# Sharing the attention normalisation of the first five groups between ScalarE, GpSimd and VectorE, with a sign folded into the block mask and a new order of group steps

A Trainium2 kernel in raw Bass, reviewed for correctness before it was run.

## The reference

~~~python
import numpy as np
import jax
import jax.numpy as jnp
def _softmax(x, axis=-1):
    return jax.nn.softmax(x, axis=axis)
def _gelu(x):
    return jax.nn.gelu(x, approximate=True)
def _silu(x):
    return jax.nn.silu(x)
def _sigmoid(x):
    return jax.nn.sigmoid(x)
def _layernorm(x, axis=-1, eps=1e-05):
    m = jnp.mean(x, axis=axis, keepdims=True)
    v = jnp.var(x, axis=axis, keepdims=True)
    return (x - m) / jnp.sqrt(v + eps)
def _scatter_add(tgt, idx, src, axis=0):
    return tgt.at[idx].add(src)
def _segment_sum(src, seg, n):
    return jax.ops.segment_sum(src, seg, n)
kernel_name = 'mk_seq_postln_d1_jaxref_r8_e687d2'
def setup_inputs(seed: int=0):
    np.random.seed(seed)
    _w = jnp.asarray
    def _L0_attn_setup():
        import jax, jax.numpy as jnp
        import numpy as np
        DIM = 128
        HEADS = 16
        HEAD_DIM = DIM // HEADS
        FEAT = 32
        B, N = (4, 512)
        def _elu1(x):
            return jnp.where(x > 0, x + 1.0, jnp.exp(x))
        key = jax.random.key(seed)
        k_x, k_qkv, k_proj, k_wo, k_bo = jax.random.split(key, 5)
        x = jax.random.normal(k_x, (B, N, DIM), dtype=jnp.float32)
        w_qkv = jax.random.normal(k_qkv, (DIM, 3 * DIM), dtype=jnp.float32) * (1.0 / np.sqrt(DIM))
        proj_matrix = jax.random.normal(k_proj, (HEADS, HEAD_DIM, FEAT), dtype=jnp.float32) * (1.0 / np.sqrt(HEAD_DIM))
        w_out = jax.random.normal(k_wo, (DIM, DIM), dtype=jnp.float32) * (1.0 / np.sqrt(DIM))
        b_out = jax.random.normal(k_bo, (DIM,), dtype=jnp.float32) * 0.01
        return {'x': x, 'w_qkv': w_qkv, 'proj_matrix': proj_matrix, 'w_out': w_out, 'b_out': b_out}
    _L0_attn_in = _L0_attn_setup()
    def _L0_ffn_setup():
        import jax, jax.numpy as jnp
        import numpy as np
        B, S, H, F, E = (4, 256, 128, 512, 8)
        key = jax.random.key(seed)
        ks = jax.random.split(key, 8)
        s = 1.0 / np.sqrt(H)
        sf = 1.0 / np.sqrt(F)
        return {'x': jax.random.normal(ks[0], (B, S, H), jnp.float32), 'wr': jax.random.uniform(ks[1], (H, E), jnp.float32, -s, s), 'br': jax.random.uniform(ks[2], (E,), jnp.float32, -s, s), 'w1': jax.random.uniform(ks[3], (E, H, F), jnp.float32, -s, s), 'b1': jax.random.uniform(ks[4], (E, F), jnp.float32, -s, s), 'w2': jax.random.uniform(ks[5], (E, F, H), jnp.float32, -sf, sf), 'b2': jax.random.uniform(ks[6], (E, H), jnp.float32, -sf, sf)}
    _L0_ffn_in = _L0_ffn_setup()
    _d = {'L0_attn_x': _L0_attn_in['x'], 'L0_attn_w_qkv': _L0_attn_in['w_qkv'], 'L0_attn_proj_matrix': _L0_attn_in['proj_matrix'], 'L0_attn_w_out': _L0_attn_in['w_out'], 'L0_attn_b_out': _L0_attn_in['b_out'], 'L0_ffn_wr': _L0_ffn_in['wr'], 'L0_ffn_br': _L0_ffn_in['br'], 'L0_ffn_w1': _L0_ffn_in['w1'], 'L0_ffn_b1': _L0_ffn_in['b1'], 'L0_ffn_w2': _L0_ffn_in['w2'], 'L0_ffn_b2': _L0_ffn_in['b2']}
    _x0 = _d['L0_attn_x']
    _d['L0_attn_x'] = jax.random.normal(jax.random.fold_in(jax.random.key(seed), 1), (4, 1024, 128), dtype=_x0.dtype)
    del _x0
    return _d
def reference(L0_attn_x, L0_attn_w_qkv, L0_attn_proj_matrix, L0_attn_w_out, L0_attn_b_out, L0_ffn_wr, L0_ffn_br, L0_ffn_w1, L0_ffn_b1, L0_ffn_w2, L0_ffn_b2):
    def _L0_attn_ref(x, w_qkv, proj_matrix, w_out, b_out):
        import jax, jax.numpy as jnp
        import numpy as np
        DIM = 128
        HEADS = 16
        HEAD_DIM = DIM // HEADS
        FEAT = 32
        B, N = (4, 512)
        def _elu1(x):
            return jnp.where(x > 0, x + 1.0, jnp.exp(x))
        b, n, d = x.shape
        h, hd = (HEADS, HEAD_DIM)
        qkv = x @ w_qkv
        q, k, v = jnp.split(qkv, 3, axis=-1)
        to_heads = lambda t: t.reshape(b, n, h, hd).transpose(0, 2, 1, 3)
        q, k, v = (to_heads(q), to_heads(k), to_heads(v))
        q_proj = _elu1(jnp.einsum('bhnd,hdf->bhnf', q, proj_matrix))
        k_proj = _elu1(jnp.einsum('bhnd,hdf->bhnf', k, proj_matrix))
        kv = jnp.einsum('bhnf,bhnd->bhfd', k_proj, v)
        attn = jnp.einsum('bhnf,bhfd->bhnd', q_proj, kv)
        k_sum = k_proj.sum(axis=2)
        z = 1.0 / (jnp.einsum('bhnf,bhf->bhn', q_proj, k_sum) + 1e-08)
        attn = attn * z[..., None]
        out = attn.transpose(0, 2, 1, 3).reshape(b, n, d)
        return out @ w_out + b_out
    def _L0_ffn_ref(x, wr, br, w1, b1, w2, b2):
        import jax, jax.numpy as jnp
        import numpy as np
        B, S, H, F, E = (4, 256, 128, 512, 8)
        scores = jnp.einsum('bsh,he->bse', x, wr) + br
        expert_id = jnp.argmax(scores, axis=-1)
        h = jnp.einsum('bsh,ehf->ebsf', x, w1) + b1[:, None, None, :]
        h = jax.nn.gelu(h, approximate=False)
        y = jnp.einsum('ebsf,efh->ebsh', h, w2) + b2[:, None, None, :]
        one_hot = jax.nn.one_hot(expert_id, E, dtype=x.dtype)
        out = jnp.einsum('ebsh,bse->bsh', y, one_hot)
        return out
    x = L0_attn_x
    x = _layernorm(x + _L0_attn_ref(x, L0_attn_w_qkv, L0_attn_proj_matrix, L0_attn_w_out, L0_attn_b_out), axis=-1)
    x = _layernorm(x + _L0_ffn_ref(x, L0_ffn_wr, L0_ffn_br, L0_ffn_w1, L0_ffn_b1, L0_ffn_w2, L0_ffn_b2), axis=-1)
    return x
_drawn_inputs = setup_inputs
def setup_inputs(seed=0):
    import zlib
    import numpy as np
    out = dict(_drawn_inputs(seed))
    spreads = {}
    factors = {'L0_ffn_b1': 3.144}
    for name, (base, spread) in spreads.items():
        noise = np.random.default_rng([zlib.crc32(name.encode()), seed]).standard_normal(out[name].shape)
        drawn = base * np.exp(spread * noise) if base else spread * noise
        out[name] = jnp.asarray(drawn.astype(out[name].dtype))
    for name, factor in factors.items():
        out[name] = (out[name] * factor).astype(out[name].dtype)
    return out
~~~

## The kernel before

This version passed the check below.

Parts that the change does not touch are left out, as marked.

~~~python
from contextlib import ExitStack
import concourse.bass as bass
from concourse import mybir
F32 = mybir.dt.float32
F32R = mybir.dt.float32r
BF16 = mybir.dt.bfloat16
I32 = mybir.dt.int32
ALU = mybir.AluOpType
ACT = mybir.ActivationFunctionType
AX = mybir.AxisListType
ENG = mybir.EngineType
P = 128
LN_EPS = 1e-5
DEN_EPS = 1e-8
def build(nc, x, w_qkv, proj, w_out, b_out, wr, br, w1, b1, w2, b2, out):
    B, N, D = x.shape
    H, HD, F = proj.shape
    E, _, FF = w1.shape
    T = B * N // P
    TB = N // P
    GT = 4
    G = T // GT
    NF = H * F
    C = NF // P
    HC = H // C
    CD = HC * HD
    FC = FF // P
    NT = T + E - 1
    CAP = B * N + P
    RW = D + 4
    NO_TOKEN = 1 << 20
# ... lines 32 to 35 left out
    sorted_rows = nc.dram_tensor("sorted_rows", [E * CAP, RW], F32, kind="Internal").ap()
    ctx = ExitStack()
    with ctx:
        def sb(name, shape, dt=F32):
            return ctx.enter_context(nc.sbuf_tensor(name, shape, dt))
        def sem(name):
            return ctx.enter_context(nc.semaphore(name))
        pair = [ctx.enter_context(nc.psum_tensor(f"pair{i}", [P, 1024], F32)) for i in range(3)]
        bank = [pair[i // 2][:, (i % 2) * 512:(i % 2 + 1) * 512] for i in range(6)]
        bank += [ctx.enter_context(nc.psum_tensor(f"bank{i}", [P, 512], F32)) for i in range(6, 8)]
# ... lines 46 to 59 left out
        bout_score = sb("bout_score", [P, E])
        block_mask = sb("block_mask", [P, 2 * D])
        ones_kv = sb("ones_kv", [P, CD])
        den_eps = sb("den_eps", [P, 1])
        zero = sb("zero", [P, 1])
        minus_one = sb("minus_one", [P, 1])
        share = sb("share", [P, 1], BF16)
        wout_sb = sb("wout_sb", [P, D + E])
        bout_sb = sb("bout_sb", [P, D])
        wr_sb = sb("wr_sb", [P, E])
        br_sb = sb("br_sb", [P, E])
        WB = 6
        w1_slot = sb("w1_slot", [P, WB, FF])
        WX = FF + D + FC
        w2_sb = sb("w2_sb", [P, E * WX])
        w2_parts = w2_sb[:, :].rearrange("p (e x) -> p e x", e=E)
        b1_rows = sb("b1_rows", [E * FC, P])
        minus_half = sb("minus_half", [P, 6])
        apart = sb("apart", [P, 408])
        region = sb("region", [P, E])
        region_up = sb("region_up", [P, E])
        x_all = sb("x_all", [P, T, D])
        xT_all = sb("xT_all", [P, 2, T * P], F32R)
        KB = 4
        kfeat = sb("kfeat", [P, KB, NF])
        VB = 2 * GT
        ksum = sb("ksum", [P, 2, NF])
        vals = sb("vals", [P, VB, D + E])
        x_score = sb("x_score", [P, T, E])
        kvT = sb("kvT", [P, 2 * D])
        kv_diag = sb("kv_diag", [P, B * 2 * D])
        QB = 4
        XR = 4
        qexp = sb("qexp", [P, QB, 512])
        qfeat = sb("qfeat", [P, 2, C, 512])
        den_inv = sb("den_inv", [P, 2, 512])
        newton = sb("newton", [P, 512])
        attnT = sb("attnT", [P, 2, GT * P])
        res = sb("res", [P, 2, GT, D])
        stats = sb("stats", [P, GT, 6])
# ... lines 100 to 138 left out
        PR = 8
        PC = 3
        NPF = E * CAP // (P * PR * PC)
        assert NPF * P * PR * PC == E * CAP
        pad_rows = sb("pad_rows", [P, PR, RW])
        XS = 13
# ... lines 145 to 205 left out
        kvT_turned = sem("kvT_turned")
        kv_kept = sem("kv_kept")
        xb_done = sem("xb_done")
        q_pre = sem("q_pre")
        q_exp = sem("q_exp")
        q_done = sem("q_done")
        den_pre = sem("den_pre")
        attn_pre = sem("attn_pre")
        log_ready = sem("log_ready")
        inv_ready = sem("inv_ready")
        newton_ready = sem("newton_ready")
        rden_ready = sem("rden_ready")
        attnT_ready = sem("attnT_ready")
        out_pre = sem("out_pre")
        res_ready = sem("res_ready")
        stats_ready = sem("stats_ready")
        mv_ready = sem("mv_ready")
        ve_ready = sem("ve_ready")
        rstd_ready = sem("rstd_ready")
        shift_ready = sem("shift_ready")
        number_ready = sem("number_ready")
        x1_ready = sem("x1_ready")
        mid_ready = sem("mid_ready")
        scaled_ready = sem("scaled_ready")
        score_ready = sem("score_ready")
# ... lines 231 to 261 left out
        TAB_E, TAB_A, TAB_B, TAB_C = 8, 14, 33, 49
# ... lines 263 to 279 left out
        HALF = NF // 2
        UT, UB = T // 2, TB // 2
        def pair_sums(u):
            return u - (u + 1) // UB if u > 0 else 0
        def summed(u):
            return u % UB < UB - 1
# ... lines 286 to 288 left out
        kvT_part = [pair[i][:, HALF:512] for i in range(3)]
        kv_bank, xT_bank = bank[6], bank[7]
        def kvT_pair(b):
            return ((b + 1) * TB + 4) % 3 if b < B - 1 else 2
        kexp = qexp
        hT = qfeat[:, 0, 2:4, :]
        q_bank = [bank[7], bank[0], bank[1], bank[2]]
        num_bank, den_bank = bank[3], bank[6]
        o_tiles = pair[2][:, :].rearrange("p (a f) -> p a f", a=2)[:, :, 0:2 * (D + E)].rearrange("p a (i f) -> p a i f", i=2)
        def rank_slots(g):
            return bank[5 if g < G - 3 else 7][:, 384:384 + (GT + 1) * E]
        xs_bank, h_bank, y_bank = bank[0], [bank[1], bank[2]], [bank[3], bank[6], bank[4], bank[5]]
        GA, GB = 4, 6
        NA, NB = [-((E * (P - 1) - g * GT * P) // P) for g in (GA, GB)]
        assert NA < XS < NB < NT and (NT - XS) * RW <= T * D and (NB - XS) * RW <= 2 * GT * D
        BATCHES = [range(0, 6), range(29, 32), range(32, 34), range(34, 37)]
        ROOTS = [range(t, t + 4) for t in range(6, 26, 4)] + [range(26, 29)]
        ROOT_OF = {t: n for n, tiles in enumerate(ROOTS) for t in tiles}
        ROOT_STEPS = 12
        ROOT_FROM = {tiles[-1] + 1 + i: (n, 4 * i) for n, tiles in enumerate(ROOTS) for i in range(ROOT_STEPS // 4)}
        ALONE = BATCHES[-1][-1] + 1
        assert ALONE == NT - 2
        LAST_OF = {tiles[-1]: j for j, tiles in enumerate(BATCHES)}
        BATCH_OF = {t: j for j, tiles in enumerate(BATCHES) for t in tiles}
        LAST_ROWS = len(BATCHES[-1])
        MOST_ROWS = max(len(tiles) for tiles in BATCHES)
        NORMALISED_IN = {s: (s - 6,) for s in range(6, 28)}
        NORMALISED_IN |= {28: (22, 23), 29: (24,), 30: (25,), 31: (26,), 32: (27, 28), 33: (29, 30), 34: (31,), 35: (32, 33)}
        POWER_BEFORE = {27: 1, 30: 2, 34: 3}
        assert MOST_ROWS <= 6
        assert sorted(t for tiles in NORMALISED_IN.values() for t in tiles) == list(range(ALONE - LAST_ROWS))
        assert all(BATCHES[BATCH_OF[t]][-1] <= s if t in BATCH_OF else ROOTS[ROOT_OF[t]][-1] + 3 <= s
                   for s, tiles in NORMALISED_IN.items() for t in tiles)
        def row_slot(t):
# ... lines 323 to 391 left out
        def _(pool):
            g_ = nc.gpsimd
            g_.memset(ones_bf[:, :], 1.0)
            g_.memset(share[:, :], 1.0 / P).then_inc(ones_ready, 1)
            g_.memset(ident[:, :], 1.0).then_inc(zeroed, 1)
            g_.memset(head_mask[:, :], 1.0).then_inc(zeroed, 1)
            g_.memset(mean_of[:, :], 1.0 / D)
            g_.memset(zero[:, :], 0.0)
            g_.memset(minus_one[:, :], -1.0)
            g_.memset(den_eps[:, :], DEN_EPS)
            g_.memset(ln_eps[:, :], LN_EPS)
            pool.wait_ge(zeroed, 2)
            g_.affine_select(out=ident[:, :], in_=ident[:, :], compare_op=ALU.is_equal, fill=0.0, base=0,
                             pattern=[[-1, P]], channel_multiplier=1).then_inc(ident_ready, 1)
            g_.affine_select(out=head_mask[:, :], in_=head_mask[:, :], compare_op=ALU.is_ge, fill=0.0, base=0,
                             pattern=[[-HD, H]], channel_multiplier=1).then_inc(zeroed, 1)
            g_.memset(block_mask[:, :], 1.0).then_inc(zeroed, 1)
            g_.memset(before[:, :], 1.0).then_inc(zeroed, 1)
            pool.wait_ge(zeroed, 3)
            g_.affine_select(out=head_mask[:, :], in_=head_mask[:, :], compare_op=ALU.is_ge, fill=0.0, base=HD - 1,
                             pattern=[[HD, H]], channel_multiplier=-1).then_inc(mask_ready, 1)
            g_.memset(ones_kv[:, :], 1.0)
            g_.memset(onehot[:, :, :], 0.0)
            g_.memset(minus_half[:, :], -0.5)
            g_.memset(same_tile[:, :, :], 1.0).then_inc(zeroed, 1)
            g_.memset(ones_e[:, :], 1.0)
            g_.memset(tiles_end[:, :], 0.0)
            g_.memset(second_end[:, :], float(NA))
            pool.wait_ge(zeroed, 6)
            g_.memset(same_tile[:, :, 0:1], 0.0)
            g_.affine_select(out=before[:, :], in_=before[:, :], compare_op=ALU.is_gt, fill=0.0, base=0,
                             pattern=[[1, P]], channel_multiplier=-1)
            g_.affine_select(out=block_mask[:, :], in_=block_mask[:, :], compare_op=ALU.is_ge, fill=0.0, base=0,
                             pattern=[[0, 2 * C], [-F, HC], [0, HD]], channel_multiplier=1).then_inc(zeroed, 1)
            pool.wait_ge(zeroed, 7)
            g_.affine_select(out=block_mask[:, :], in_=block_mask[:, :], compare_op=ALU.is_ge, fill=0.0, base=F - 1,
                             pattern=[[0, 2 * C], [F, HC], [0, HD]], channel_multiplier=-1)
            g_.iota(region[:, :], pattern=[[CAP, E]], base=0, channel_multiplier=0, allow_small_or_imprecise_dtypes=True)
            g_.iota(next_row[:, :], pattern=[[CAP, E]], base=0, channel_multiplier=0, allow_small_or_imprecise_dtypes=True)
            g_.iota(tile_no[:, :], pattern=[[1, NT]], base=0, channel_multiplier=0, allow_small_or_imprecise_dtypes=True)
            g_.iota(region_up[:, :], pattern=[[CAP, E]], base=1 - P, channel_multiplier=0,
                    allow_small_or_imprecise_dtypes=True).then_inc(pool_consts, 1)
            g_.memset(pad_rows[:, :, :], 0.0).then_inc(zeroed, 1)
            pool.wait_ge(zeroed, 8)
            g_.iota(pad_rows[:, :, D:D + 1].bitcast(I32), pattern=[[0, PR], [0, 1]], base=NO_TOKEN, channel_multiplier=0).then_inc(pads_ready, 1)
            g_.memset(x1[:, :, :, :], 0.0).then_inc(zeroed, 1)
            def residual_base(g):
                tiles = slice(g * GT, (g + 1) * GT)
                pool.wait_ge(x_turned, (g + 1) * GT)
                g_.tensor_tensor(x_all[:, tiles, :], x_all[:, tiles, :],
                                 bout_sb[:, :].unsqueeze(1).to_broadcast([P, GT, D]), ALU.add).then_inc(xb_done, 1)
            def score_base(g):
                tiles = slice(g * GT, (g + 1) * GT)
                at = g * GT % VB
                pool.wait_ge(v_ready, (g + 1) * GT)
                pool.wait_ge(wout_ready, 2)
                g_.tensor_tensor(x_score[:, tiles, :], vals[:, at:at + GT, D:D + E],
                                 bout_score[:, :].unsqueeze(1).to_broadcast([P, GT, E]), ALU.add).then_inc(xw_ready, 1)
            def inverse_deviation(g):
                par = g % 2
                pool.wait_ge(ve_ready, g + 1)
                reach(pool, x1_ready, GT * (g - 1))
                g_.tensor_tensor(rstd[:, par, :], var_eps[:, par, :], minus_half[:, 0:GT], ALU.pow).then_inc(rstd_ready, 1)
            def token_numbers(g):
                ring = g % XR
                if g == 0:
                    pool.wait_ge(zeroed, 9)
                if g >= XR:
                    pool.wait_ge(scattered[ring], 16 * GT * (g // XR))
                g_.iota(x1[:, ring, :, D:D + 1].bitcast(I32), pattern=[[P, GT], [0, 1]], base=g * GT * P,
                        channel_multiplier=1).then_inc(number_ready, 1)
            def scatter(g, tiles):
                ring = g % XR
                pool.wait_ge(dest_ready, g + 1)
                pool.wait_ge(number_ready, g + 1)
                if g == 0:
                    pool.wait_ge(prefilled, 16 * NPF)
                for i in tiles:
                    pool.wait_ge(x1_ready, GT * g + i + 1)
                    g_.indirect_dma_start(out=sorted_rows, out_offset=bass.IndirectOffsetOnAxis(ap=dest[:, ring, i:i + 1], axis=0),
                                          in_=x1[:, ring, i, :], in_offset=None).then_inc(scattered[ring], 16)
                    if g >= G - 3 and (i < GT - 1 or g == G - 1):
                        keep_apart()
            def group_step(s):
                if 0 <= s - 4 < G:
                    scatter(s - 4, range(GT))
                if 0 <= s - 2 < G:
                    inverse_deviation(s - 2)
                    token_numbers(s - 2)
            last_token = pool.to_reg(B * N - 1)
            def inverse_deviations(j):
                at = slice(BATCHES[j][0], BATCHES[j][-1] + 1)
                pool.wait_ge(ve3_ready, j + 1)
                g_.tensor_tensor(rstd3[:, at], ve3[:, at], minus_half[:, 0:len(BATCHES[j])], ALU.pow).then_inc(rstd3_ready, 1)
            kept = [0]
            def keep_apart():
                reach(pool, apart_set, kept[0])
                g_.memset(apart[:, :], 0.0).then_inc(apart_set, 1)
                kept[0] += 1
            def store(t):
                pool.wait_ge(y_ready, t + 1)
                g_.indirect_dma_start(out=out_rows, out_offset=bass.IndirectOffsetOnAxis(ap=row_slot(t)[:, D:D + 1].bitcast(I32), axis=0),
                                      in_=row_slot(t)[:, 0:D], in_offset=None, bounds_check=last_token,
# ... lines 495 to 497 left out
            def pair_sum(u):
                n = pair_sums(u)
                pool.wait_ge(k_done, 2 * u + 2)
                reach(pool, ksum_added, n - 1)
                at = 2 * u % KB
                g_.tensor_tensor(ksum[:, n % 2, :], kfeat[:, at, :], kfeat[:, at + 1, :], ALU.add).then_inc(ksum_ready, 1)
            for u in range(UT):
                if summed(u):
                    pair_sum(u)
                if u % 2:
                    score_base(u // 2)
            pool.wait_ge(const_in, 16 * 2)
            for g in range(G):
                residual_base(g)
# ... lines 512 to 531 left out
        def _(pe):
# ... lines 533 to 588 left out
            def turn_kv(b):
                pe.wait_ge(kvT_kept, b + 1)
                pe.wait_ge(k_done, min((b + 1) * TB + 2, T))
                for a in range(2):
                    last = nc.tensor.transpose(kvT_part[kvT_pair(b)][:, a * P:(a + 1) * P], kvT[:, a * P:(a + 1) * P], ident[:, :])
# ... lines 594 to 600 left out
            def score_weights():
# ... lines 602 to 604 left out
                mm(bank[4][:, P + E:P + 2 * E], bout_col[:, :].to_broadcast([P, P]), wr_mid[:, :], start=True, stop=True).then_inc(wout_pre, 1)
            def q_chunk(g, k):
                n = g * C + k
                reach(pe, q_done, n - QB + 1)
# ... lines 609 to 617 left out
            for u in range(UT + 3):
# ... lines 619 to 629 left out
                if 0 <= u - 1 < UT:
# ... lines 631 to 635 left out
                    if u == UT:
                        q_chunk(0, 1)
                    add_kv(2 * u - 1)
            def attend_half(g, a, out, done):
                b = g * GT // TB
                for k in range(C):
                    heads = slice(k * CD, (k + 1) * CD)
                    at = (b * 2 + a) * D + k * CD
                    last = mm(out[heads, :], kv_diag[:, at:at + CD], qfeat[:, g % 2, k, :], start=True, stop=True, skip_group_check=True)
                last.then_inc(done, 1)
            def denominators(g):
                pe.wait_ge(q_done, C * (g + 1))
                pe.wait_ge(kv_kept, B)
                reach(pe, newton_ready, g)
                attend_half(g, 1, den_bank, den_pre)
            def numerators(g):
                reach(pe, attnT_ready, g)
                attend_half(g, 0, num_bank, attn_pre)
            def stay_awake(n, out):
                for _ in range(n):
                    mm(out, ones_bf[:, :], share[:, :].to_broadcast([P, 512]), start=True, stop=True)
            def project(g):
                pe.wait_ge(attnT_ready, g + 1)
                reach(pe, res_ready, g)
                reach(pe, mid_ready, g)
                for i in range(GT):
                    last = mm(o_tiles[:, i // 2, i % 2, :], attnT[:, g % 2, i * P:(i + 1) * P], wout_sb[:, :],
                              start=True, stop=True)
                last.then_inc(out_pre, 1)
# ... lines 665 to 668 left out
                if g < G - 3:
                    pe.wait_ge(mid_ready, g + 2)
                mm(rank_slots(g), before[:, :], onehot[:, :, :].rearrange("p i e -> p (i e)"), start=True, stop=False)
                for i in range(GT):
                    last = mm(rank_slots(g)[:, (i + 1) * E:(GT + 1) * E], ones_bf[:, :],
                              onehot[:, i:i + 1, :].to_broadcast([P, GT - i, E]), start=False, stop=(i == GT - 1))
                last.then_inc(rank_pre, 1)
            def group_step(s):
                if 0 < s < G:
                    q_chunk(s, 0)
                    q_chunk(s, 1)
                    q_chunk(s, 2)
                if 0 <= s - 2 < G:
                    project(s - 2)
                if 0 <= s - 1 < G:
                    denominators(s - 1)
                    numerators(s - 1)
                if s < G:
                    q_chunk(s, 3)
                if 0 <= s - 3 < G:
                    ranks(s - 3)
            w_at = {}
            def weights_of(t):
                w_at[t] = offset(pe, ENG.PE, w_tab, t, (E - 1) * WX)
                if t == 0:
                    pe.wait_ge(ffn_in, 16 * (FC + 1))
            def turn(t):
                pe.wait_ge(xs_loaded[t % XS], 16 * (t // XS + 1))
                reach(pe, xsT_ready, t)
                nc.tensor.transpose(xs_bank[:, 0:P], row_slot(t)[:, 0:D], ident[:, :]).then_inc(xs_turned, 1)
# ... lines 699 to 706 left out
            def down(t):
                if t == 0:
                    pe.wait_ge(attnT_ready, G)
                if t == 2:
                    pe.wait_ge(res_ready, G)
# ... lines 712 to 763 left out
        def _(act):
            a_ = nc.scalar
            a_.preload_act_table_set("natural_log_exp_and_others")
            act.wait_ge(w_turned, 2)
            a_.copy(wT[:, :, :].rearrange("p a b -> p (a b)"), bank[0][:, 0:2 * P]).then_inc(w_turn_kept, 1)
            act.wait_ge(ident_ready, 1)
            a_.copy(wkv_part[:, 0, NF:NF + D], wqkv_sb[:, 2 * D:3 * D]).then_inc(w_high, 1)
            def high_weights(part, of):
                a_.copy(part[:, 0, 0:NF], of).then_inc(w_high, 1)
            act.wait_ge(w_feat_pre, 1)
            high_weights(wkv_part, bank[2][:, :])
            def keep_xT(g):
                act.wait_ge(x_turned, (g + 1) * GT)
                a_.copy(xT_all[:, 0, g * 512:(g + 1) * 512], xT_bank[:, :]).then_inc(xT_high, 1)
            def exp_keys(t):
                act.wait_ge(kv_pre, t + 1)
                reach(act, k_done, t - 2)
                e = kexp[:, t % 3, :].rearrange("p (a f) -> p a f", a=2)
                if t % 2:
                    a_.activation(e, keys[t % 3], ACT.Relu, bias=zero[:, :], scale=-1.0).then_inc(k_neg, 1)
                    act.wait_ge(k_neg, t // 2 + 1)
                    a_.activation(kexp[:, t % 3, :], kexp[:, t % 3, :], ACT.Exp, bias=zero[:, :], scale=-1.0).then_inc(k_exp, 1)
                else:
                    a_.activation(e, keys[t % 3], ACT.Exp).then_inc(k_exp, 1)
            def keep_values(t):
                if t >= VB:
                    act.wait_ge(kv_added, t - VB + 1)
                    act.wait_ge(xw_ready, (t - VB) // GT + 1)
                a_.copy(vals[:, t % VB, :], values[t % 3]).then_inc(v_ready, 1)
            def keep_kvT(b):
                act.wait_ge(kv_added, (b + 1) * TB)
                reach(act, kvT_turned, b)
                a_.copy(kvT[:, :], kv_bank[:, 0:2 * P]).then_inc(kvT_kept, 1)
            def exp_q(g, k):
                n = g * C + k
                act.wait_ge(q_pre, n + 1)
                reach(act, q_done, n - QB + 1)
                if n in (0, 2, 3):
                    act.wait_ge(k_done, (T - 2, 0, T - 1, T)[n])
                a_.activation(qexp[:, (n + 2) % QB, :], q_bank[n % QB][:, :], ACT.Exp, bias=minus_one[:, :]).then_inc(q_exp, 1)
            keep_xT(0)
            act.wait_ge(w_feat_pre, 2)
            high_weights(wq_part, bank[5][:, :])
            act.wait_ge(wout_turned, 1)
            a_.copy(woutT[:, :], bank[4][:, 0:P]).then_inc(woutT_ready, 1)
            for u in range(UT + 2):
                if u == UT + 1:
                    exp_q(0, 0)
                    exp_q(0, 1)
                if u > UB and u % UB == 1:
                    keep_kvT(u // UB - 1)
                if 0 <= u < UT:
                    for t in (2 * u, 2 * u + 1):
                        exp_keys(t)
                        keep_values(t)
                if u % 2 == 0 and u // 2 + 1 < G:
                    keep_xT(u // 2 + 1)
            def inverse(g):
                act.wait_ge(den_pre, g + 1)
                reach(act, rden_ready, g - 1)
                a_.activation(den_inv[:, g % 2, :], den_bank[:, :], ACT.Ln, bias=den_eps[:, :]).then_inc(log_ready, 1)
                act.wait_ge(log_ready, g + 1)
                a_.activation(den_inv[:, g % 2, :], den_inv[:, g % 2, :], ACT.Exp, bias=zero[:, :], scale=-1.0).then_inc(inv_ready, 1)
            def layer_norm(g, tiles=range(GT)):
                par = g % 2
                act.wait_ge(shift_ready, g + 1)
                act.wait_ge(number_ready, g + 1)
                for i in tiles:
                    a_.activation(x1[:, g % XR, i, 0:D], res[:, par, i, :], ACT.Identity,
                                  bias=shift[:, par, i:i + 1], scale=rstd[:, par, i:i + 1]).then_inc(x1_ready, 1)
            def group_step(s):
                if 0 < s < G:
                    exp_q(s, 0)
                    exp_q(s, 1)
                if s < G:
                    exp_q(s, 2)
                if 0 <= s - 3 < G:
                    layer_norm(s - 3)
                if 0 <= s - 1 < G:
                    inverse(s - 1)
                if s < G:
                    exp_q(s, 3)
            w_at = {}
            def keep_rows(t):
                act.wait_ge(xs_turned, t + 1)
                reach(act, hid_pre, t - 1)
                a_.copy(xsT[:, t % 2, :], xs_bank[:, 0:P]).then_inc(xsT_ready, 1)
                w_at[t] = offset(act, ENG.Activation, w_tab, t, (E - 1) * WX)
            def gelu(t):
                if t == 0:
                    act.wait_ge(b1_ready, 1)
                    act.wait_ge(attn_pre, G)
                reach(act, y_pre, t - 1)
                act.wait_ge(hid_pre, t + 1)
                for k in range(FC):
                    a_.activation(hT[:, t % 2, k * P:(k + 1) * P], h_bank[t % 2][:, k * P:(k + 1) * P], ACT.Gelu,
                                  bias=w2_sb[:, bass.ds(w_at[t] + (FF + D + k), 1)]).then_inc(hT_ready, 1)
            def tile_step(s):
# ... lines 862 to 887 left out
            def inverse_deviation(n, tiles):
                at = slice(tiles[0] - ALONE, tiles[-1] + 1 - ALONE)
                act.wait_ge(mv3_ready, tiles[-1] + 1)
                a_.activation(log3[:, at], mv3[:, tiles[0]:tiles[-1] + 1, 1], ACT.Ln, bias=ln_eps[:, :]).then_inc(log3_ready, 1)
                act.wait_ge(log3_ready, n + 1)
                a_.activation(inv3[:, at], log3[:, at], ACT.Exp, bias=zero[:, :], scale=-0.5).then_inc(inv3_ready, 1)
            inverse_deviation(0, (NT - 2,))
            inverse_deviation(1, (NT - 1,))
        @block.vector
        def _(dve):
# ... lines 898 to 903 left out
            v.tensor_tensor(wkv_part[:, 1, NF:NF + D], wqkv_sb[:, 2 * D:3 * D], wkv_part[:, 0, NF:NF + D].bitcast(F32),
                            ALU.subtract).then_inc(w_low, 1)
            def low_weights(part, of):
                v.tensor_tensor(part[:, 1, 0:NF], of, part[:, 0, 0:NF].bitcast(F32), ALU.subtract).then_inc(w_low, 1)
            dve.wait_ge(w_high, 2)
            low_weights(wkv_part, bank[2][:, :])
            dve.wait_ge(wr_mean, 1)
            v.tensor_tensor(wr_mid[:, :], wr_sb[:, :], bank[3][:, 0:E], ALU.subtract).then_inc(wr_mid_ready, 1)
            dve.wait_ge(wr_mid_ready, 1)
            v.tensor_copy(wkv_part[:, 0, NF + D:NF + D + E], wr_mid[:, :]).then_inc(wr_high, 1)
            dve.wait_ge(wr_high, 1)
            v.tensor_tensor(wkv_part[:, 1, NF + D:NF + D + E], wr_mid[:, :], wkv_part[:, 0, NF + D:NF + D + E].bitcast(F32),
                            ALU.subtract).then_inc(wr_low, 1)
            def low_part(g):
                cols = slice(g * 512, (g + 1) * 512)
                dve.wait_ge(xT_high, g + 1)
                v.tensor_tensor(xT_all[:, 1, cols], xT_bank[:, :], xT_all[:, 0, cols].bitcast(F32),
                                ALU.subtract).then_inc(xT_low, 1)
            def features(t):
                e, f, k = [a.rearrange("p (a f) -> p a f", a=2) if a is not keys[t % 3] else a
                           for a in (kexp[:, t % 3, :], kfeat[:, t % KB, :], keys[t % 3])]
                dve.wait_ge(k_exp, t + 1)
                if t % 2 == 0:
                    v.tensor_scalar(kexp[:, t % 3, :], kexp[:, t % 3, :], 1.0, None, ALU.min).then_inc(k_min, 1)
                    dve.wait_ge(k_min, t // 2 + 1)
                if t > TB and t % TB == 4:
# ... lines 930 to 958 left out
            def q_features(g, k):
                n = g * C + k
                dve.wait_ge(q_exp, n + 1)
                reach(dve, attn_pre, g - 1)
                v.scalar_tensor_tensor(qfeat[:, g % 2, k, :], q_bank[n % QB][:, :], 1.0, qexp[:, (n + 2) % QB, :],
                                       ALU.max, ALU.min).then_inc(q_done, 1)
            q_features(0, 0)
            q_features(0, 1)
            keep_kv(B - 1)
            def newton_first(g):
                dve.wait_ge(inv_ready, g + 1)
                v.scalar_tensor_tensor(newton[:, :], den_bank[:, :], DEN_EPS, den_inv[:, g % 2, :],
                                       ALU.add, ALU.mult).then_inc(newton_ready, 1)
            def newton_second(g):
                dve.wait_ge(newton_ready, g + 1)
                v.scalar_tensor_tensor(newton[:, :], newton[:, :], 2.0, den_inv[:, g % 2, :],
                                       ALU.subtract, ALU.mult).then_inc(rden_ready, 1)
            def normalise(g):
                dve.wait_ge(rden_ready, g + 1)
                dve.wait_ge(attn_pre, g + 1)
                reach(dve, out_pre, g - 1)
                v.scalar_tensor_tensor(attnT[:, g % 2, :], num_bank[:, :], -1.0, newton[:, :],
                                       ALU.mult, ALU.mult).then_inc(attnT_ready, 1)
            def add_x(g):
                dve.wait_ge(out_pre, g + 1)
                dve.wait_ge(xb_done, g + 1)
                reach(dve, x1_ready, GT * (g - 1))
                v.tensor_tensor(res[:, g % 2, :, :].rearrange("p (a i) d -> p a i d", a=2), o_tiles[:, :, :, 0:D],
                                x_all[:, g * GT:(g + 1) * GT, :].rearrange("p (a i) d -> p a i d", a=2), ALU.add).then_inc(res_ready, 1)
            def add_x_score(g):
                dve.wait_ge(xw_ready, g + 1)
                v.tensor_tensor(mid_score[:, g % 2, :, :].rearrange("p (a i) d -> p a i d", a=2), o_tiles[:, :, :, D:D + E],
                                x_score[:, g * GT:(g + 1) * GT, :].rearrange("p (a i) d -> p a i d", a=2),
                                ALU.add).then_inc(mid_ready, 1)
            def statistics(g, i):
# ... lines 994 to 1047 left out
                ring = g % XR
                dve.wait_ge(pick_ready, g + 1)
                if g >= XR:
                    dve.wait_ge(scattered[ring], 16 * GT * (g // XR))
                with nc.allow_low_precision(reason="row numbers are exact integers"):
                    v.tensor_reduce(dest[:, ring, :], row_pick[:, :, :], AX.X, ALU.add).then_inc(dest_ready, 1)
            def group_step(s):
                attn, route = 0 <= s - 2 < G, 0 <= s - 3 < G
                if attn:
                    newton_first(s - 2)
                if s > 3:
                    rows(s - 4)
                if attn:
                    newton_second(s - 2)
                if route:
                    scale_scores(s - 3)
                if attn:
                    normalise(s - 2)
                if route:
                    shift_of(s - 3)
                if s:
                    q_features(s - 1, 3)
                if route:
                    bias_scores(s - 3)
                if s:
                    q_features(s, 0)
                if route:
                    best_score(s - 3)
                if s:
                    q_features(s, 1)
                if route:
                    is_best(s - 3)
                q_features(s, 2)
                if route:
                    count_best(s - 3)
                if attn:
                    add_x(s - 2)
                if route:
                    choose(s - 3)
                if attn:
                    add_x_score(s - 2)
                    for i in range(GT):
# ... lines 1090 to 1105 left out
            def used_rows(start):
                tab().tensor_tensor(used_i[:, :], next_row[0:1, :], start[0:1, :], ALU.subtract).then_inc(tab_step, 1)
            def used_tiles():
                tab().tensor_scalar(tiles_i[:, :], used_i[:, :], P.bit_length() - 1, None, ALU.arith_shift_right).then_inc(tab_step, 1)
# ... lines 1110 to 1168 left out
            def normalise_tile(t):
# ... lines 1170 to 1172 left out
                else:
                    dve.wait_ge(rstd3_ready, BATCH_OF[t] + 1)
                v.tensor_scalar(row, row, mv3[:, t, 0:1], rstd3[:, t:t + 1], ALU.subtract, ALU.mult).then_inc(y_ready, 1)
            def normalise_tiles(s):
                for t in NORMALISED_IN.get(s, ()):
# ... lines 1178 to 1215 left out
            q_features(7, 0)
            tab().tensor_scalar(tiles_end[:, :], tiles_end[:, :], float(NA), None, ALU.min).then_inc(tab_step, 1)
            best_score(4)
            q_features(7, 1)
# ... lines 1220 to 1226 left out
            add_x(5)
            tab().tensor_tensor(first_tiles[:, :], tiles_end[:, 1:E + 1], tiles_end[:, 0:E], ALU.subtract).then_inc(tab_step, 1)
            choose(4)
            add_x_score(5)
# ... lines 1231 to 1285 left out
            bias_scores(6)
            tab().tensor_tensor(left[:, :], tiles_f[:, :], first_tiles[:, :], ALU.subtract).then_inc(tab_step, 1)
            add_x(7)
            best_score(6)
            add_x_score(7)
            tab().tensor_tensor_scan(second_end[:, 1:E + 1], ones_e[:, :], left[:, :], float(NA), ALU.mult, ALU.add).then_inc(tab_step, 1)
            statistics(7, 0)
            tab().tensor_scalar(second_end[:, :], second_end[:, :], float(NB), None, ALU.min).then_inc(tab_step, 1)
            is_best(6)
            statistics(7, 1)
            ends_passed(second_end, second, NB - NA)
            count_best(6)
            statistics(7, 2)
            tab().tensor_tensor(second_tiles[:, :], second_end[:, 1:E + 1], second_end[:, 0:E], ALU.subtract).then_inc(tab_step, 1)
            choose(6)
            statistics(7, 3)
            tab().tensor_tensor(both_tiles[:, :], first_tiles[:, :], second_tiles[:, :], ALU.add).then_inc(tab_step, 1)
            moments(7, 0)
            moments(7, 1)
            tab().tensor_tensor(kept[:, :], both_tiles[:, 0:E - 1], first_tiles[:, 1:E], ALU.subtract).then_inc(tab_step, 1)
            moments(7, 2)
            moments(7, 3)
# ... lines 1308 to 1371 left out
            normalise_tiles(6)
            tab().tensor_tensor(left[:, :], tiles_f[:, :], both_tiles[:, :], ALU.subtract).then_inc(tab_step, 1)
            weights_of(8)
            add_row(7)
            tab().tensor_tensor_scan(tiles_end[:, 1:E + 1], ones_e[:, :], left[:, :], float(NB), ALU.mult, ALU.add).then_inc(tab_step, 1)
            add_bias(8)
            tab().tensor_tensor(kept[:, :], tiles_f[:, 0:E - 1], both_tiles[:, 1:E], ALU.subtract).then_inc(tab_step, 1)
            row_statistics(7)
            tab().tensor_scalar(jump[:, :], kept[:, :], -float(P), float(CAP), ALU.mult, ALU.add).then_inc(tab_step, 1)
# ... lines 1381 to 1417 left out
            def normalise_alone(t, n):
                row = row_slot(t)[:, 0:D]
                dve.wait_ge(root_step, 3 * n + 3)
                v.tensor_scalar(row, row, mv3[:, t, 0:1], rstd3[:, t:t + 1], ALU.subtract, ALU.mult).then_inc(y_ready, 1)
            last = BATCHES[-1]
            add_row(NT - 2)
# ... lines 1424 to 1441 left out
_INS = ['L0_attn_x', 'L0_attn_w_qkv', 'L0_attn_proj_matrix', 'L0_attn_w_out', 'L0_attn_b_out', 'L0_ffn_wr',
        'L0_ffn_br', 'L0_ffn_w1', 'L0_ffn_b1', 'L0_ffn_w2', 'L0_ffn_b2']
_OUTS = [((4, 1024, 128), 'float32')]
def kernel(**inputs):
# ... lines 1446 to 1451 left out
    for name in _INS:
        a = _np.ascontiguousarray(inputs[name])
        arrays[f"in_{name}_dram"] = a
        args.append(nc.dram_tensor(f"in_{name}_dram", a.shape, _mybir.dt.from_np(a.dtype), kind="ExternalInput").ap())
    for i, (shape, dtype) in enumerate(_OUTS):
        dt = _mybir.dt.from_np(_np.dtype(dtype))
        args.append(nc.dram_tensor(f"out_{i}_dram", shape, dt, kind="ExternalOutput").ap())
# ... lines 1459 to 1463 left out
~~~

## The change

The change takes work off VectorE in the attention phase. For the first `G - 3` groups, ScalarE copies the numerators out of PSUM into `num_sb`, GpSimd multiplies them by the approximate inverse denominator, and VectorE finishes the Newton correction and the product in one instruction. The numerator half of `block_mask` becomes -1, so `(newton - 2) * num_sb` has the right sign. With the numerator bank freed by the copy, PE issues its fourth query chunk before the projection, and VectorE runs its query features ahead of `normalise`.

~~~diff
--- before.py
+++ after.py
@@ -74,8 +74,9 @@
         w2_sb = sb("w2_sb", [P, E * WX])
         w2_parts = w2_sb[:, :].rearrange("p (e x) -> p e x", e=E)
         b1_rows = sb("b1_rows", [E * FC, P])
         minus_half = sb("minus_half", [P, 6])
+        num_sb = sb("num_sb", [P, 512])
         apart = sb("apart", [P, 408])
         region = sb("region", [P, E])
         region_up = sb("region_up", [P, E])
         x_all = sb("x_all", [P, T, D])
@@ -214,8 +215,9 @@
         log_ready = sem("log_ready")
         inv_ready = sem("inv_ready")
         newton_ready = sem("newton_ready")
         rden_ready = sem("rden_ready")
+        num_kept = sem("num_kept")
         attnT_ready = sem("attnT_ready")
         out_pre = sem("out_pre")
         res_ready = sem("res_ready")
         stats_ready = sem("stats_ready")
@@ -297,8 +299,9 @@
         o_tiles = pair[2][:, :].rearrange("p (a f) -> p a f", a=2)[:, :, 0:2 * (D + E)].rearrange("p a (i f) -> p a i f", i=2)
         def rank_slots(g):
             return bank[5 if g < G - 3 else 7][:, 384:384 + (GT + 1) * E]
         xs_bank, h_bank, y_bank = bank[0], [bank[1], bank[2]], [bank[3], bank[6], bank[4], bank[5]]
+        POOL_GROUPS = G - 3
         GA, GB = 4, 6
         NA, NB = [-((E * (P - 1) - g * GT * P) // P) for g in (GA, GB)]
         assert NA < XS < NB < NT and (NT - XS) * RW <= T * D and (NB - XS) * RW <= 2 * GT * D
         BATCHES = [range(0, 6), range(29, 32), range(32, 34), range(34, 37)]
@@ -404,9 +407,10 @@
             g_.affine_select(out=ident[:, :], in_=ident[:, :], compare_op=ALU.is_equal, fill=0.0, base=0,
                              pattern=[[-1, P]], channel_multiplier=1).then_inc(ident_ready, 1)
             g_.affine_select(out=head_mask[:, :], in_=head_mask[:, :], compare_op=ALU.is_ge, fill=0.0, base=0,
                              pattern=[[-HD, H]], channel_multiplier=1).then_inc(zeroed, 1)
-            g_.memset(block_mask[:, :], 1.0).then_inc(zeroed, 1)
+            g_.memset(block_mask[:, 0:D], -1.0)
+            g_.memset(block_mask[:, D:2 * D], 1.0).then_inc(zeroed, 1)
             g_.memset(before[:, :], 1.0).then_inc(zeroed, 1)
             pool.wait_ge(zeroed, 3)
             g_.affine_select(out=head_mask[:, :], in_=head_mask[:, :], compare_op=ALU.is_ge, fill=0.0, base=HD - 1,
                              pattern=[[HD, H]], channel_multiplier=-1).then_inc(mask_ready, 1)
@@ -451,8 +455,12 @@
                 par = g % 2
                 pool.wait_ge(ve_ready, g + 1)
                 reach(pool, x1_ready, GT * (g - 1))
                 g_.tensor_tensor(rstd[:, par, :], var_eps[:, par, :], minus_half[:, 0:GT], ALU.pow).then_inc(rstd_ready, 1)
+            def numerators_times_inverse(g):
+                pool.wait_ge(inv_ready, g + 1)
+                pool.wait_ge(num_kept, g + 1)
+                g_.tensor_tensor(num_sb[:, :], num_sb[:, :], den_inv[:, g % 2, :], ALU.mult).then_inc(rden_ready, 1)
             def token_numbers(g):
                 ring = g % XR
                 if g == 0:
                     pool.wait_ge(zeroed, 9)
@@ -472,8 +480,10 @@
                                           in_=x1[:, ring, i, :], in_offset=None).then_inc(scattered[ring], 16)
                     if g >= G - 3 and (i < GT - 1 or g == G - 1):
                         keep_apart()
             def group_step(s):
+                if 0 <= s - 2 < POOL_GROUPS:
+                    numerators_times_inverse(s - 2)
                 if 0 <= s - 4 < G:
                     scatter(s - 4, range(GT))
                 if 0 <= s - 2 < G:
                     inverse_deviation(s - 2)
@@ -648,9 +658,11 @@
                 pe.wait_ge(kv_kept, B)
                 reach(pe, newton_ready, g)
                 attend_half(g, 1, den_bank, den_pre)
             def numerators(g):
-                reach(pe, attnT_ready, g)
+                if g > POOL_GROUPS:
+                    pe.wait_ge(attnT_ready, g)
+                reach(pe, num_kept, min(g, POOL_GROUPS))
                 attend_half(g, 0, num_bank, attn_pre)
             def stay_awake(n, out):
                 for _ in range(n):
                     mm(out, ones_bf[:, :], share[:, :].to_broadcast([P, 512]), start=True, stop=True)
@@ -677,14 +689,16 @@
                 if 0 < s < G:
                     q_chunk(s, 0)
                     q_chunk(s, 1)
                     q_chunk(s, 2)
+                if 0 <= s - 2 < POOL_GROUPS:
+                    q_chunk(s, 3)
                 if 0 <= s - 2 < G:
                     project(s - 2)
                 if 0 <= s - 1 < G:
                     denominators(s - 1)
                     numerators(s - 1)
-                if s < G:
+                if s < G and not 0 <= s - 2 < POOL_GROUPS:
                     q_chunk(s, 3)
                 if 0 <= s - 3 < G:
                     ranks(s - 3)
             w_at = {}
@@ -820,11 +834,16 @@
                     keep_xT(u // 2 + 1)
             def inverse(g):
                 act.wait_ge(den_pre, g + 1)
                 reach(act, rden_ready, g - 1)
+                reach(act, newton_ready, g - 1)
                 a_.activation(den_inv[:, g % 2, :], den_bank[:, :], ACT.Ln, bias=den_eps[:, :]).then_inc(log_ready, 1)
                 act.wait_ge(log_ready, g + 1)
                 a_.activation(den_inv[:, g % 2, :], den_inv[:, g % 2, :], ACT.Exp, bias=zero[:, :], scale=-1.0).then_inc(inv_ready, 1)
+            def keep_numerators(g):
+                act.wait_ge(attn_pre, g + 1)
+                reach(act, attnT_ready, g)
+                a_.copy(num_sb[:, :], num_bank[:, :]).then_inc(num_kept, 1)
             def layer_norm(g, tiles=range(GT)):
                 par = g % 2
                 act.wait_ge(shift_ready, g + 1)
                 act.wait_ge(number_ready, g + 1)
@@ -840,8 +859,10 @@
                 if 0 <= s - 3 < G:
                     layer_norm(s - 3)
                 if 0 <= s - 1 < G:
                     inverse(s - 1)
+                if 0 <= s - 1 < POOL_GROUPS:
+                    keep_numerators(s - 1)
                 if s < G:
                     exp_q(s, 3)
             w_at = {}
             def keep_rows(t):
@@ -976,10 +997,15 @@
             def normalise(g):
                 dve.wait_ge(rden_ready, g + 1)
                 dve.wait_ge(attn_pre, g + 1)
                 reach(dve, out_pre, g - 1)
-                v.scalar_tensor_tensor(attnT[:, g % 2, :], num_bank[:, :], -1.0, newton[:, :],
-                                       ALU.mult, ALU.mult).then_inc(attnT_ready, 1)
+                if g < POOL_GROUPS:
+                    dve.wait_ge(newton_ready, g + 1)
+                    v.scalar_tensor_tensor(attnT[:, g % 2, :], newton[:, :], 2.0, num_sb[:, :],
+                                           ALU.subtract, ALU.mult).then_inc(attnT_ready, 1)
+                else:
+                    v.scalar_tensor_tensor(attnT[:, g % 2, :], num_bank[:, :], 1.0, newton[:, :],
+                                           ALU.mult, ALU.mult).then_inc(attnT_ready, 1)
             def add_x(g):
                 dve.wait_ge(out_pre, g + 1)
                 dve.wait_ge(xb_done, g + 1)
                 reach(dve, x1_ready, GT * (g - 1))
@@ -1056,22 +1082,19 @@
                 if attn:
                     newton_first(s - 2)
                 if s > 3:
                     rows(s - 4)
-                if attn:
-                    newton_second(s - 2)
                 if route:
                     scale_scores(s - 3)
-                if attn:
-                    normalise(s - 2)
-                if route:
                     shift_of(s - 3)
                 if s:
                     q_features(s - 1, 3)
                 if route:
                     bias_scores(s - 3)
                 if s:
                     q_features(s, 0)
+                if attn:
+                    normalise(s - 2)
                 if route:
                     best_score(s - 3)
                 if s:
                     q_features(s, 1)
~~~

## The check

The check is the build for the chip, then a run in the instruction-level simulator with its race detector on. The run must end, and the outputs must be finite and agree with the reference within bounds. The ways it can end:

A. it passes
B. a data race: two accesses to the same memory (SBUF, PSUM or DRAM) that nothing orders, a PSUM bank conflict among them
C. a semaphore race: a wait that different increments can meet, or an increment or clear that is not ordered with a wait and can change what the wait sees
D. deadlock or hang: instructions wait on each other for ever, whether the build finds the cycle, the simulator stops, or the run times out
E. NaN or inf turns up in an output or on the way
F. wrong values: finite, but they differ from the reference by more than the check allows
G. a read of memory that was never written or still holds another tile's data, or an access out of bounds
H. the build refuses the kernel: no space, an operand or instruction that the hardware rules do not allow, or a check of the builder such as low-precision accumulation
I. the chip stops the program with an error

## The review, before the run

With these shapes T=32, G=8, C=4 and `POOL_GROUPS`=5. The VectorE tail shown starts at step 7 (`q_features(7, 0)`, `add_x(5)`, `choose(4)`). So `group_step` there should cover s=0..6, which is `normalise` for groups 0..4. That matches `POOL_GROUPS`, and groups 5..7 keep `newton_second` in the unchanged tail.

**Sign.** `kv_diag` takes numerators at a=0, and the mask is -1 on columns 0:D.
- Groups below 5 compute (den·inv − 2)·(−num·inv) = num·inv·(2 − den·inv).
- Later groups compute (−num)·(den·inv − 2)·inv, the same value, and the factor in `normalise` changed from -1.0 to 1.0.
- The code of `keep_kv` is hidden. A product with `block_mask` is assumed.

**`block_mask` setup.** The first memset has no increment, but the second half's increment follows it on the same engine. `ones_bf` before `share` already relies on that pattern. The `zeroed` counts stay 4, 5, 6, 7.

**`num_sb`, one buffer.**
- ScalarE writes group g after `reach(act, attnT_ready, g)`, so `normalise(g-1)` has read it.
- GpSimd updates it in place after `num_kept` ≥ g+1 and `inv_ready` ≥ g+1.
- VectorE reads it after `rden_ready` ≥ g+1. All three hand-overs are closed.

**`num_bank` (bank 3).**
- `numerators(1..5)` wait for `num_kept` ≥ g, the copy of group g-1.
- Group 5 waits for 5, and group 4's copy is the last.
- Groups 6 and 7 wait for `attnT_ready` ≥ g, because `normalise(5)` and `normalise(6)` read the bank itself.
- The ScalarE read follows `attn_pre`. No bank conflict appears.

**`den_inv`, two slots.** For groups 0 to 4 its readers outside `inverse` are now `newton_first` and the GpSimd product; for groups 5 to 7 they are `newton_first` and `newton_second`. `inverse(g)` waits for both `rden_ready` and the added `newton_ready` at g-1, which covers group g-2. `inverse(7)` needs `rden_ready` 6, which is `newton_second(5)`.

**`rden_ready` has two incrementing engines.** GpSimd makes increments 1..5 and VectorE 6..8. `normalise(4)` waits for 5 on VectorE before `newton_second(5)` runs, so the order is fixed and no wait can be met by the wrong increment.

**`newton`.** With `newton_second` gone from the loop, `normalise` now waits for `newton_ready` itself. That closes the same-engine read after write. The next `newton_first` waits for `inv_ready`, which in the group steps follows PE's `denominators` and, ahead of that, `project`'s wait for this group's `attnT_ready`, so `normalise` has read it.

**Moved query chunk.** For s=2..6, `q_chunk(s, 3)` needs `q_done` ≥ 4s, which is `q_features(s-1, 3)`.
- VectorE now issues that ahead of `normalise(s-2)`. In the old order PE would have waited for a feature behind a `normalise` that does not depend on it.
- Bank 2 is free by then, and the `q_pre` order is unchanged.

**Deadlock, step s.**
- GpSimd's product s-2 needs the copy from ScalarE step s-1.
- `normalise(s-2)` needs that product and `exp_q(s, 0)`, which opens ScalarE step s.
- PE's `project(s-2)` follows, then the denominators and numerators s-1, then ScalarE's `inverse(s-1)` and copy s-1, then `exp_q(s, 3)`.
- `q_features(s, 3)` is only wanted at step s+1.
- GpSimd's step s-1 needs VectorE step s-1 only. No cycle exists.

**Lost indirect ordering.** `shift_of` no longer follows the waits in `normalise`. However, `newton_first(s-2)` waits for `inv_ready` s-1, which on ScalarE follows `layer_norm(s-4)`. The old `shift` slot is therefore already read. The reads of the rank slots in bank 5 for group s-4 still precede `normalise(s-2)`, so PE's projection into bank 5 stays behind them.

**Build.** `num_sb` adds 2 KiB per partition. The visible tensors, with estimates for the hidden ones, come to about 185 KiB of the roughly 208 KiB that the Trainium skill's SBUF page calls usable. One semaphore is added. GpSimd touches only SBUF operands.

The least trusted place is `rden_ready`, incremented by two engines, together with the unseen start of the VectorE tail.

A 88%, B 3%, C 2%, D 2%, E 0.5%, F 2%, G 0.5%, H 1.5%, I 0.5%

Forecast: A

## The result

The version passed the check. It also gave the right result on a Trainium2 chip.

## An earlier try

An earlier version of this change failed with a data race:

~~~text
RaceCondition: Single-core race (core 0)
READ(newton) without proper synchronization with prior op WRITE(newton) which is DVE instruction #78, but this READ is only synchronized with DVE instructions through #75.
Prior Instruction I-6143 : DVE TensorScalarPtr wait:S[inv_ready]>=1 out=[dt.float32@newton_set:[[512, 128], [1, 512]]] in=[dt.float32@bank6_set:[[512, 128], [1, 512]], 0.00000001, dt.float32@den_inv_set:[[1024, 128], [1, 512]]] op0=AluOpType.add reverse0=False op1=AluOpType.mult reverse1=False apply_transpose=False is_tensor_scalar_addr=False is_scalar_tensor_tensor=True is_tensor_tensor_scan=False negate_second_output=False  update:S[newton_ready]++1
Current Instruction I-6151 : DVE TensorScalarPtr wait:S[attn_pre]>=1 out=[dt.float32@attnT_set:[[1024, 128], [1, 512]]] in=[dt.float32@newton_set:[[512, 128], [1, 512]], 2, dt.float32@num_sb_set:[[512, 128], [1, 512]]] op0=AluOpType.subtract reverse0=False op1=AluOpType.mult reverse1=False apply_transpose=False is_tensor_scalar_addr=False is_scalar_tensor_tensor=True is_tensor_tensor_scan=False negate_second_output=False  update:S[attnT_ready]++1
~~~

From that version to this one:

~~~diff
--- before.py
+++ after.py
@@ -993,18 +993,19 @@
             def newton_second(g):
                 dve.wait_ge(newton_ready, g + 1)
                 v.scalar_tensor_tensor(newton[:, :], newton[:, :], 2.0, den_inv[:, g % 2, :],
                                        ALU.subtract, ALU.mult).then_inc(rden_ready, 1)
             def normalise(g):
                 dve.wait_ge(rden_ready, g + 1)
                 dve.wait_ge(attn_pre, g + 1)
                 reach(dve, out_pre, g - 1)
                 if g < POOL_GROUPS:
+                    dve.wait_ge(newton_ready, g + 1)
                     v.scalar_tensor_tensor(attnT[:, g % 2, :], newton[:, :], 2.0, num_sb[:, :],
                                            ALU.subtract, ALU.mult).then_inc(attnT_ready, 1)
                 else:
                     v.scalar_tensor_tensor(attnT[:, g % 2, :], num_bank[:, :], 1.0, newton[:, :],
                                            ALU.mult, ALU.mult).then_inc(attnT_ready, 1)
             def add_x(g):
                 dve.wait_ge(out_pre, g + 1)
                 dve.wait_ge(xb_done, g + 1)
                 reach(dve, x1_ready, GT * (g - 1))
~~~

## Which parts matter

Each of these was run through the same check:

- the change without its part at lines 827 to 844 (from `def layer_norm(g, tiles=range(GT)):`) of the kernel before: deadlocked ("DeadlockException: Deadlock detected! / simulate(): machine quiescent with 26 timeline(s) still parked — deadlock: /   core 0 I-1996: parked on DeviceAcquire { device: Engine { engine: PE, component: WAIT_STAGE }, role: OTHER, parts: DeviceParts { mask: 65535, mode: 0 } }")
- the change without its part at lines 980 to 1074 (from `v.scalar_tensor_tensor(attnT[:, g % 2, :], num_bank[:, :], -1.0, newto`) of the kernel before: failed with a semaphore race ("SemaphoreRace: DVE (I-6147) waits for semaphore $168 rden_ready >= 1, which can be met by Pool (I-908) (incremented it to 1) and also by DVE (I-6145) (incremented it to 2): on hardware the wait may pass after either.")

## Why

Three runs decide most of this; the rest is read from the code.

**Newton read after write on VectorE.** `newton_first(g)` writes `newton`, and `normalise(g)` reads it on the same engine. In the kernel before, two waits stood between them: `newton_second` waited for `newton_ready`, and `normalise` waited for the `rden_ready` that `newton_second` raised. For groups 0 to 4 `rden_ready` now comes from GpSimd. That product waits for `inv_ready` and `num_kept`, and neither follows `newton_first(g)`.

`attn_pre` does not help either. `numerators(g)` follows `denominators(g)`, which reaches only `newton_ready` g, one short of this group.

The earlier try lacked `dve.wait_ge(newton_ready, g + 1)` and failed with "READ(newton) without proper synchronization with prior op WRITE(newton)". The printed waits, `inv_ready` and `attn_pre` at 1, are group 0's. Adding that one line gave the passing version. The Trainium skill, in "VectorE: DVE Perf Modes", says the drain after a Vector instruction does not make such a read safe and reports stale reads measured on trn2. Those were between consecutive instructions, and the page says one Vector instruction in between removed them; here query features stand between the two, so the measured case is not exactly this one.

**One semaphore, two incrementing engines.** GpSimd raises `rden_ready` to 1..5. `newton_second`, whose remaining calls lie in unprinted lines of the tail, must raise it for groups 5 to 7. `normalise(4)` waits for 5 before VectorE goes on to group 5, so no one wait can be met by increments of both engines.

Leaving out the part that rewrites `normalise` and reorders VectorE's `group_step` kept `newton_second` in `group_step`. The tool then reported that `rden_ready >= 1` "can be met by Pool (I-908) (incremented it to 1) and also by DVE (I-6145) (incremented it to 2)". Sharing the semaphore needs the same groups to leave one engine as enter the other, and the second engine to start after the first's last increment has been waited for.

**The copy that frees the bank.** `a_.copy(num_sb[:, :], num_bank[:, :]).then_inc(num_kept, 1)` is the only visible increment of `num_kept`. The run without the lines at 827 to 844, the definition and call of `keep_numerators`, deadlocked.

By code order, PE's `group_step(2)` issues `project(0)` before `numerators(1)`. `project(0)` needs `attnT_ready` 1 from `normalise(0)`. That needs `rden_ready` 1 from GpSimd, which needs the missing `num_kept` 1. The message names a PE instruction parked on the wait stage but no semaphore, so this chain is a reading.

**Reuse of `num_sb`.** `reach(act, attnT_ready, g)` holds copy g until `normalise(g-1)` has read the buffer. It looks redundant in the printed order: `attn_pre` g+1 comes from `numerators(g)`, which PE issues after `project(g-1)` has waited for `attnT_ready` g. No run leaves it out by itself.

**Reuse of bank 3.** `reach(pe, num_kept, min(g, POOL_GROUPS))` covers groups 1 to 5. `if g > POOL_GROUPS` covers groups 6 and 7, whose predecessors are read straight from PSUM. Both look redundant: `project(g-1)`, which PE issues before `numerators(g)` (for groups 1 to 6 in the same `group_step`), already waits for `attnT_ready` g, and for groups 1 to 5 that follows `num_kept` g. No run leaves them out.

**Reuse of `den_inv`.** `reach(act, newton_ready, g - 1)` states the order after `newton_first(g-2)`. It looks redundant: `inverse(g)` already waits for `den_pre` g+1, and `denominators(g)` waited for `newton_ready` g. No run leaves it out.

**Sign.** With -1 in `block_mask[:, 0:D]`, groups below 5 compute (den·inv − 2)·(−num·inv). The other groups compute (−num)·((den·inv − 2)·inv). Both equal num·inv·(2 − den·inv). Keeping -1.0 in the second branch would flip the sign for groups 5 to 7 (not run).

**Not settled.** PE's earlier `q_chunk(s, 3)` and the new place of `normalise` among the query features were not varied by themselves. By the waits shown, the former looks like a scheduling choice.

## On a chip

This version also gave the right result on a Trainium2 chip, so the numbers are confirmed there, though nothing shown says how many runs that was or how timing might vary between them. The orderings rest on semaphore waits in the code and on the race detector's pass, not on that chip result.

## The review in hindsight

The forecast was right. Two steps decided it, and the runs confirm both. The review noted that "With `newton_second` gone from the loop, `normalise` now waits for `newton_ready` itself", which is the one wait that separates the passing version from the earlier try. It also counted the increments of `rden_ready`, 1..5 on GpSimd and 6..8 on VectorE, and named that semaphore as the least trusted place. The run with `newton_second` kept in the steps failed on that semaphore.

One line is too narrow: "GpSimd's step s-1 needs VectorE step s-1 only." The product at that step also waits for ScalarE's `inv_ready` and `num_kept`, and the scatter waits for `x1_ready`. These come from earlier ScalarE steps, so the conclusion that no cycle exists still holds.

## What to carry to other kernels

When a middle instruction moves to another engine, list the waits it carried for its neighbours: an order that ran through it, even between two instructions of one engine, has to be found again in the waits that remain or be given its own. When two engines take turns at incrementing one semaphore, count which engine makes each increment and check that the second cannot start until the first's last one has been waited for. When a new copy becomes the only source of a semaphore, its waits and its increments have to come in together.
